# A change to a kernel

A Trainium2 kernel in raw Bass. Each change is traced through the code before it is run; then its result is given, and at the end why.

## The inputs

From the reference program:

~~~python
kernel_name = 'mk_gnn_preln_d1_gnn_r8_646952'
_drawn_inputs = setup_inputs
def setup_inputs(seed: int=0):
    np.random.seed(seed)
    _w = jnp.asarray
    def _rec_inputs():
        import jax
        import jax.numpy as jnp
        _gk = jax.random.key(seed)
        x = -0.000202 + 1 * jax.random.normal(jax.random.fold_in(_gk, 1), (12500, 64), jnp.float32)
        src = jax.random.randint(jax.random.fold_in(_gk, 2), (200000,), 0, 12500, jnp.int32)
        dst = jax.random.randint(jax.random.fold_in(_gk, 3), (200000,), 0, 12500, jnp.int32)
        _o = jnp.argsort(dst, stable=True)
        src = src[_o]
        dst = dst[_o]
        edge_attr_64 = -8.16379e-05 + 0.999858 * jax.random.normal(jax.random.fold_in(_gk, 12), (200000, 64), jnp.float32)
        return (x, src, dst, edge_attr_64)
    x, src, dst, edge_attr_64 = _rec_inputs()
    def _L0_gnn_setup():
        import jax, jax.numpy as jnp
        import numpy as np
        N_NODES = 12500
        N_EDGES = 200000
        IN_SIZE = 64
        OUT_SIZE = 64
        N_HEADS = 2
        NEG_SLOPE = 0.2
        BN_EPS = 1e-05
        key = jax.random.key(seed)
        ks = jax.random.split(key, 8)
        atom = jax.random.normal(ks[0], (N_NODES, IN_SIZE), dtype=jnp.float32)
        bond = jax.random.normal(ks[1], (N_EDGES, IN_SIZE), dtype=jnp.float32)
        W = jax.random.normal(ks[2], (IN_SIZE, OUT_SIZE * N_HEADS), dtype=jnp.float32) * 0.1
        attn_l = jax.random.normal(ks[3], (N_HEADS, OUT_SIZE), dtype=jnp.float32) * 0.1
        attn_r = jax.random.normal(ks[4], (N_HEADS, OUT_SIZE), dtype=jnp.float32) * 0.1
        bn_gamma = jnp.ones((OUT_SIZE,), dtype=jnp.float32)
        bn_beta = jnp.zeros((OUT_SIZE,), dtype=jnp.float32)
        src = jax.random.randint(ks[5], (N_EDGES,), 0, N_NODES, dtype=jnp.int32)
        dst = jax.random.randint(ks[6], (N_EDGES,), 0, N_NODES, dtype=jnp.int32)
        return {'atom': atom, 'bond': bond, 'W': W, 'attn_l': attn_l, 'attn_r': attn_r, 'bn_gamma': bn_gamma, 'bn_beta': bn_beta, 'src': src, 'dst': dst}
    _L0_gnn_all = _L0_gnn_setup()
    _L0_gnn_in = {k: v for k, v in _L0_gnn_all.items() if k in ('W', 'attn_l', 'attn_r', 'bn_gamma', 'bn_beta')}
    del _L0_gnn_all
    return {'x': x, 'src': src, 'dst': dst, 'edge_attr_64': edge_attr_64, 'L0_gnn_W': _L0_gnn_in['W'], 'L0_gnn_attn_l': _L0_gnn_in['attn_l'], 'L0_gnn_attn_r': _L0_gnn_in['attn_r'], 'L0_gnn_bn_gamma': _L0_gnn_in['bn_gamma'], 'L0_gnn_bn_beta': _L0_gnn_in['bn_beta']}
def setup_inputs(seed=0):
    import zlib
    import numpy as np
    out = dict(_drawn_inputs(seed))
    spreads = {'L0_gnn_bn_gamma': (1.0, 0.2), 'L0_gnn_bn_beta': (0.0, 0.1)}
    factors = {}
    for name, (base, spread) in spreads.items():
        noise = np.random.default_rng([zlib.crc32(name.encode()), seed]).standard_normal(out[name].shape)
        drawn = base * np.exp(spread * noise) if base else spread * noise
        out[name] = jnp.asarray(drawn.astype(out[name].dtype))
    for name, factor in factors.items():
        out[name] = (out[name] * factor).astype(out[name].dtype)
    return out
~~~

## The kernel

This version passes the check below. Parts that the changes do not touch are left out, as marked.

~~~python
import concourse.bass as bass
from concourse import mybir
from contextlib import ExitStack
N, E, F, H = 12500, 200000, 64, 2
P = 128
EPP = 2
GROUP = P * EPP
WIN = 32
CG = 16
CT = CG * EPP
NQ = 4
GQ, TQ = CG // NQ, CT // NQ
RAW = 2
CHUNK = CG * GROUP
NCH = -(-E // CHUNK)
# ... lines 16 to 27 left out
NP_, NB = 125, 100
assert NP_ * NB == N
PS = (0, 112, 125)
EW_ROWS = 12512
F1 = F + 1
BIG = 1.0e37
NEG_SLOPE, LN_EPS, BN_EPS = 0.2, 1e-5, 1e-5
# ... lines 35 to 37 left out
assert E % GT == 0 and N % GT == 0
NR = 2
ZBL = NP_ * NR
# ... lines 41 to 46 stand in the diff
def gnn_kernel(nc, x, src, dst, ea, w_l, gb_l, first_l, src_l, dst_l, dst_pad, base_l, base_q, ea_t, out):
    f32, i32 = mybir.dt.float32, mybir.dt.int32
    ALU, ACT, AX = mybir.AluOpType, mybir.ActivationFunctionType, mybir.AxisListType
    def view(ap, dims, off=0):
        return bass.AP(ap.tensor, ap.offset + off, [list(ap.ap[0])] + [list(d) for d in dims])
    with ExitStack() as ctx:
        def sb(name, shape, dt=f32):
            return ctx.enter_context(nc.sbuf_tensor(name, shape, dt))
        def sem(name):
            return ctx.enter_context(nc.semaphore(name))
# ... lines 57 to 59 left out
        state_tab = nc.dram_tensor("state_tab", (N, SROW), f32, kind="Internal").ap()
        acc = sb("acc", [P, H, NACC])
        accf = acc[:, :, :].rearrange("p h n -> p (h n)")
        GS, ES, BS = CT * FH, CT * F1, CG // 2 * GROUP
        XR = GS + ES + BS
        work = sb("work", [P, XR + NZ * NR * F])
        assert XR <= NZ * NR * F and (NCH - 1) % 2 == 0
        gat = [view(work[:, :], [[CG * FH, EPP], [FH, CG], [1, FH]], i * XR) for i in range(2)]
# ... lines 68 to 74 stand in the diff
        ohT = ohT_i[:, :, :].bitcast(f32)
        srcI = sb("srcI", [P, NCH, EPP, CG], i32)
        rel_i = sb("rel_i", [P, NCH, EPP, CG], i32)
# ... lines 78 to 81 left out
        elh = sb("elh", [P, 2, EPP, H, CG])
        raw_mv = sb("raw_mv", [P, 2, EPP, CG])
        ident = sb("ident", [P, P])
        ones = sb("ones", [P, P])
# ... lines 86 to 96 left out
        gb = sb("gb", [P, 2])
# ... lines 98 to 118 left out
        fmax = sb("fmax", [1, H, 1])
        fdif = sb("fdif", [1, H])
# ... lines 121 to 133 stand in the diff
        hrow = view(accf, [[FH, NB], [1, FH]], 2 * NB * F)
        o = 2 * NB * F + NB * FH
        drw_i = view(accf, [[GW, RG], [1, GW]], o).bitcast(i32)
        erg = view(accf, [[WIN * H, RG], [1, WIN * H]], o + RG * GW)
        taken = [o + RG * GW + RG * WIN * H]
# ... lines 139 to 154 left out
        odd = view(accf, [[GROUP, RG], [1, GROUP]], NB * F + RG * H * P)[0:RP]
        assert RG * (H * P + GROUP) <= NB * F
        odd_n, wide = lend(2), lend(RG)
        ln_a, ln_b, er = lend(NB), lend(NB), lend(NB, H)
# ... lines 159 to 165 stand in the diff
        bases = lend(NGP)[BP:BP + 1].bitcast(i32)
        CLEAR = [(taken[0], H * NACC), (0, NB * F), (NB * F, 2 * NB * F), (2 * NB * F, taken[0])]
# ... lines 168 to 185 left out
        pt = [ctx.enter_context(nc.psum_tensor(f"pt{i}", [P, 512], f32)) for i in range(2)]
        p_s = ctx.enter_context(nc.psum_tensor("p_s", [P, 512], f32))
        p_m = ctx.enter_context(nc.psum_tensor("p_m", [P, 512], f32))
        p_r = ctx.enter_context(nc.psum_tensor("p_r", [P, 512], f32))
        p_q = ctx.enter_context(nc.psum_tensor("p_q", [P, 512], f32))
        po = [ctx.enter_context(nc.psum_tensor(f"po{i}", [P, 512], f32)) for i in range(2)]
# ... lines 192 to 201 left out
        wb_ps = p_q[:, 0:H * F]
        far_m, far_r = (p_q[:, H * F + i * CT:H * F + (i + 1) * CT].rearrange("p (j g) -> p j g", j=EPP) for i in range(2))
        out_banks = [pt[0], pt[1], p_m, p_r, p_q, po[0], po[1]]
# ... lines 205 to 211 stand in the diff
        src_in = sem("src_in")
        dst_in = sem("dst_in")
# ... lines 214 to 220 left out
        gat_in = [[sem(f"gat_in{q}_{k}") for k in range(NQ)] for q in range(2)]
# ... lines 222 to 225 left out
        xres_in = sem("xres_in")
        out_in = sem("out_in")
        const_ok = sem("const_ok")
        ident_ok = sem("ident_ok")
# ... lines 230 to 253 left out
        v_steps = sem("v_steps")
        e_ok = sem("e_ok")
# ... lines 256 to 259 left out
        elh_ok = sem("elh_ok")
# ... lines 261 to 273 left out
        scaled_ok = sem("scaled_ok")
        sums_made = sem("sums_made")
        sums_added = sem("sums_added")
        z_made = sem("z_made")
        z_ok = sem("z_ok")
        zT_made = sem("zT_made")
        zT_ok = sem("zT_ok")
        bn_step = sem("bn_step")
        bn_sum = sem("bn_sum")
        bn_root = sem("bn_root")
        root_warm = sem("root_warm")
        bn_ok = sem("bn_ok")
        z_normed = sem("z_normed")
        z_back = sem("z_back")
        y_ok = sem("y_ok")
# ... lines 289 to 314 left out
        r_kept = sem("r_kept")
        tln_rep = view(accf, [[1, RG * H * P]], NB * F)
        def base_regs(c, g0, g1):
            return list(nc.values_load_multi_w_load_instructions(
                bases[0:1, c * CG + g0:c * CG + g1], engines=[mybir.EngineType.DVE], min_val=0, max_val=N,
                skip_runtime_bounds_check_because="bases was clamped to [0, N] when it was made")[1])
# ... lines 321 to 327 stand in the diff
        def gathers_upto(c, k):
            return sum(len(tiles_of(i, k)) for i in range(c % 2, c + 1, 2))
        def if_flag(eng, which):
            eng.wait_ge(flag_ok, 1)
# ... lines 332 to 338 stand in the diff
        def z_seen(c):
            return list(range(z_upto(c - 2), z_upto(c - 1)))
        HT = [(i, min(i + 4, NB // EPP)) for i in range(0, NB // EPP, 4)]
        HT_OF = [[n for n, (i, _) in enumerate(HT) if b0 <= i * EPP < b1] for b0, b1 in QS]
        assert all(EPP * HT[n][1] <= b1 for ns, (_, b1) in zip(HT_OF, QS) for n in ns)
        def hT(n):
            return view(onehot[:, :, :], [[NP_, 4], [1, NP_]], (n % 2) * 4 * P)
# ... lines 346 to 351 stand in the diff
            sp.dma_start(srcI[:, 0:RAW], src_l[:, 0:RAW]).then_inc(src0_in, 16)
            sp.dma_start(first[0:RP], first_l[:, :]).then_inc(first_in, 16)
            sp.dma_start(srcI[:, RAW:NCH], src_l[:, RAW:NCH]).then_inc(src_in, 16)
            sp.dma_start(drw_i[0:RP], bass.AP(dst_pad.tensor, 1, [[GROUP, RP], [RP * GROUP, RG], [1, GW]])).then_inc(drw_in, 16)
            def load_bond(c):
                if c >= 2:
                    sp.wait_ge(bond_turned, NQ * (c - 1))
                    sp.wait_ge(bond_scored, c - 1)
                sp.dma_start(bt[c % 2], ea_t[c]).then_inc(bt_in[c % 2], 16)
            def load_dst(c):
                if c >= 1:
                    sp.wait_ge(er_added, c)
                for a in range(CG // NB4):
                    sp.dma_start(ohT_i[a * WIN:(a + 1) * WIN, :, :].rearrange("p b e -> p (b e)"),
                                 bass.AP(dst_pad.tensor, 1 + c * CHUNK + a * NB4 * GROUP, [[0, WIN], [1, NB4 * GROUP]])).then_inc(near_in, 16)
# ... lines 367 to 374 left out
            for a in range(CG // NB4):
                sp.dma_start(base_4[a * WIN:(a + 1) * WIN].rearrange("p c b -> p (c b)"),
                             bass.AP(base_q.tensor, a * NCH * NB4, [[0, WIN], [1, NCH * NB4]])).then_inc(base_in, 16)
# ... lines 378 to 381 left out
            for p0, p1 in zip(PS, PS[1:]):
                sp.dma_start(er_tab[0:N * H].rearrange("(p b) -> p b", b=NB * H)[p0:p1],
                             er[p0:p1].rearrange("p b h -> p (b h)")).then_inc(ertab_in, 16)
            sp.dma_start(er_tab[N * H:(EW_ROWS + WIN) * H].rearrange("(p e) -> p e", p=1), zrow[:, :]).then_inc(ertab_in, 16)
            sp.wait_ge(ertab_in, 48)
            sp.dma_start(er_win[:, :], bass.AP(er_tab.tensor, 0, [[H, EW_ROWS], [1, WIN * H]])).then_inc(erwin_in, 16)
            sp.wait_ge(hrow_ok, len(QS))
            for p0, p1 in zip(PS, PS[1:]):
                sp.dma_start(h_tab.rearrange("(p b) f -> p b f", b=NB)[p0:p1], hrow[p0:p1]).then_inc(htab_in, 16)
            for c in range(1, NCH):
                if c >= 2:
# ... lines 393 to 401 stand in the diff
                             ).then_inc(q_cleared, 16)
                with sp.Fori(0, E // GT) as i:
# ... lines 404 to 410 left out
                with sp.Fori(0, N // GT) as b:
                    sp.wait_ge(q_state_turned, b + 1)
# ... lines 413 to 421 stand in the diff
        @block.gpsimd
        def _(pool):
            nc.gpsimd.iota(part_i[:, :], [[1, 1]], base=0, channel_multiplier=1).then_inc(const_ok, 1)
            nc.gpsimd.memset(ident[:, :], 0.0).then_inc(const_ok, 1)
            nc.gpsimd.iota(iota_i[:, :], [[1, WIN]], base=0, channel_multiplier=0).then_inc(const_ok, 1)
            pool.wait_ge(const_ok, 3)
            nc.gpsimd.affine_select(out=ident[:, :], in_=ident[:, :], compare_op=ALU.not_equal, fill=1.0, base=0,
                                    pattern=[[-1, P]], channel_multiplier=1).then_inc(ident_ok, 1)
# ... lines 430 to 434 left out
            def gather(c, k):
                q = c % 2
                if c >= 2:
                    pool.wait_ge(e_ok, NQ * (c - 2) + k + 1)
# ... lines 439 to 454 left out
            pool.wait_ge(src_in, 16)
            pool.wait_ge(htab_in, 32)
# ... lines 457 to 463 stand in the diff
                    pool.sem_clear(producer)
                at = bass.IndirectOffsetOnAxis
                pool.wait_ge(q_init, 1)
                nc.gpsimd.affine_select(out=g_below, in_=ones[0:GT, 0:GT], compare_op=ALU.is_gt, fill=0.0, base=0,
                                        pattern=[[-1, GT]], channel_multiplier=1).then_inc(q_free, 1)
                pool.wait_ge(q_cleared, 16)
                with pool.Fori(0, E // GT) as i:
                    wait_for(q_src, 16)
                    pool.indirect_dma_start(out=g_h, out_offset=None, in_=h_tab,
                                            in_offset=at(ap=g_src, axis=0)).then_inc(q_h, 16)
                    wait_for(q_dst, 16)
                    pool.indirect_dma_start(out=g_er, out_offset=None, in_=er_tab.rearrange("(n h) -> n h", h=H),
                                            in_offset=at(ap=g_dst, axis=0)).then_inc(q_er, 16)
                    pool.indirect_dma_start(out=g_old, out_offset=None, in_=state_tab,
                                            in_offset=at(ap=g_dst, axis=0)).then_inc(q_old, 16)
                    wait_for(q_new, 1)
                    pool.indirect_dma_start(out=state_tab, out_offset=at(ap=g_to, axis=0), in_=g_new, in_offset=None,
                                            bounds_check=N - 1, oob_is_err=False).then_inc(q_stored, 16)
# ... lines 482 to 484 left out
        def _(act):
            act.dma_start(wall[:, :, :], w_l[:, :, :]).then_inc(w_in, 16)
            act.dma_start(gb[:, :], gb_l[:, :]).then_inc(w_in, 16)
# ... lines 488 to 491 left out
            def square(i):
                b0, b1 = QS[i]
                act.wait_ge(ln_centred, i + 1)
                nc.scalar.activation(xln[0:NP_, b0:b1], tln[0:NP_, b0:b1], ACT.Square).then_inc(ln_squared, 1)
            def root(i):
                b0, b1 = QS[i]
                act.wait_ge(ln_var, i + 1)
                nc.scalar.activation(ln_b[0:NP_, b0:b1], ln_a[0:NP_, b0:b1], ACT.Sqrt).then_inc(ln_root, 1)
# ... lines 500 to 505 left out
            def keep_h(i):
                b0, b1 = QS[i]
                act.wait_ge(h_ok, i + 1)
                nc.scalar.activation(hrow[0:NP_, b0:b1, 0:F], xln[0:NP_, b0:b1], ACT.Copy).then_inc(hrow_ok, 1)
            def raw_squares(c):
# ... lines 511 to 513 left out
                nc.scalar.activation(g_var, g_var, ACT.Sqrt).then_inc(raw_root, 1)
# ... lines 515 to 532 left out
            for a, b in CLEAR[0:2]:
                nc.scalar.activation(accf[0:F1, a:b], view(zero1[0:F1, :], [[0, b - a]]), ACT.Copy).then_inc(acc_zeroed, 1)
            raw_squares(1)
# ... lines 536 to 548 stand in the diff
                    act.wait_ge(open_all, c)
                nc.scalar.activation(fexp[:, :], fdif[:, :], ACT.Exp).then_inc(open_exp, 1)
# ... lines 551 to 554 left out
                if c == 0:
                    act.wait_ge(lent_free, 1)
                    act.wait_ge(htab_in, 32)
                    act.wait_ge(ertab_in, 48)
# ... lines 559 to 579 stand in the diff
            def z_block(b, made, kept):
                before = [a for a in range(b) if z_bank(a) is z_bank(b)]
                if before:
                    pe.wait_ge(kept, before[-1] + 1)
                for r in range(NR):
                    for hd in range(H):
                        c0 = (r * H + hd) * F1
                        m = mm(z_bank(b)[0:NP_, c0:c0 + F1], view(acc[0:F1, hd, 0:1], [[NR, NP_]], b * ZBL + r),
                               wz[:, hd, :], start=True, stop=True)
                m.then_inc(made, 1)
            def z_turn(b, read, turned):
                pe.wait_ge(read, b + 1)
                nc.tensor.transpose(z_turned(b), zn[0:NP_, b % 2].rearrange("p r f -> p (r f)"), ident[0:NP_, 0:NP_]
                                    ).then_inc(turned, 1)
            def er_table():
                for n, (i0, i1) in enumerate(HT):
                    pe.wait_ge(h_ok, 1 + [n in ns for ns in HT_OF].index(True))
# ... lines 597 to 612 left out
            pe.wait_ge(ident_ok, 1)
# ... lines 614 to 618 left out
            def turn(c, k):
# ... lines 620 to 622 left out
                if n >= 2:
                    pe.wait_ge(e_ok, n - 1)
# ... lines 625 to 642 left out
            def far_scores(c):
                pe.wait_ge(elh_ok, NQ * (c + 1))
                for j in range(EPP):
                    m = mm(sT_ps[:, j * P:(j + 1) * P], elh[:, c % 2, j, :, :].rearrange("p h g -> p (h g)"), ident[:, :],
                           start=False, stop=True, skip_group_check=True)
                m.then_inc(scores_made, 1)
# ... lines 649 to 655 left out
            mm(odd_ps, ones[0:RP, :], odd_n[0:RP, 0:1], start=True, stop=True).then_inc(odd_sum, 1)
            pe.wait_ge(erg_spread, 1)
            pe.wait_ge(e_ok, NQ)
            for g in range(RG):
                if g >= 2:
                    pe.wait_ge(own_ok, g - 1)
                for hd in range(H):
                    m = mm(pt[g % 2][:, hd * RP:(hd + 1) * RP], tln_rep[0:RP, (g * H + hd) * P:(g * H + hd + 1) * P],
                           ident[0:RP, 0:RP], start=True, stop=True)
                m.then_inc(erg_turned, 1)
# ... lines 666 to 683 stand in the diff
                    for b in new_z:
                        pe.wait_ge(sums_added, 2 * c)
                        z_block(b, z_made, zT_ok)
                pe.wait_ge(scans_ok, c + 1)
                mm(row_ps, ones[0:R2, 0:1], ends[:, :, :].rearrange("p i r -> p (i r)"), start=True, stop=True
                   ).then_inc(ends_turned, 1)
                if RAW <= c + 1 < NCH:
# ... lines 691 to 694 left out
                for i, t in enumerate((cin, cout)):
                    m = mm(cc_ps[:, i:i + 1], t[:, :, :].rearrange("p h g -> p (h g)"), ones[0:1, 0:1],
# ... lines 697 to 699 left out
                mm(fb_ps, ones[0:1, 0:F1], fexp[:, :], start=True, stop=True).then_inc(open_all, 1)
                pe.wait_ge(p_ok, c + 1)
                for j in range(EPP):
                    m = nc.tensor.transpose(p_e[:, :, j, :], pT[:, j * P:(j + 1) * P], ident[0:R2, 0:R2])
# ... lines 704 to 714 stand in the diff
                    for g in range(g0, g1):
                        for j in range(EPP):
                            m = mm(bank[0:F1, (g % 8) * H * WIN:(g % 8 + 1) * H * WIN], edge[c % 2][:, j, g, :],
                                   scaled[:, j * CG + g, :, :].rearrange("p h w -> p (h w)"),
                                   start=(j == 0), stop=(j == EPP - 1))
                    m.then_inc(sums_made, 1)
                if RAW <= c + 1 < NCH:
# ... lines 722 to 732 stand in the diff
                       start=True, stop=True).then_inc(q_scores, 1)
                    pe.wait_ge(q_terms, i + 1)
                    mm(p_m[0:GT, 0:H * F1], g_same, g_u.rearrange("p h f -> p (h f)"),
                       start=True, stop=True).then_inc(q_sum, 1)
                pe.sem_inc(q_state_turned, 1)
                with pe.Fori(0, N // GT) as b:
                    pe.wait_ge(q_state_in, b * 16 + 16)
                    pe.wait_ge(q_state_ok, b + 1)
                    for hd in range(H):
                        m = mm(p_r[0:F1, hd * GT:(hd + 1) * GT], g_old[:, H + hd * F1:H + (hd + 1) * F1],
                               ident[0:GT, 0:GT], start=True, stop=True)
                    m.then_inc(q_state_turned, 1)
                pe.wait_ge(q_done, 1)
# ... lines 746 to 765 stand in the diff
            v = nc.vector
            done = [v_steps, 0]
            def step(ins):
                done[1] += 1
                ins.then_inc(done[0], 1)
                dve.wait_ge(done[0], done[1])
            def also(ins):
                done[1] += 1
                ins.then_inc(done[0], 1)
            def signal(s):
                dve.sem_inc(s, 1)
            step(v.memset(ones[:, :], 1.0))
# ... lines 778 to 780 left out
            step(v.memset(wpair[:, :, :, :], 0.0))
            step(v.memset(own[:, :, :], 0.0))
# ... lines 783 to 788 stand in the diff
                step(v.memset(edge[q][:, :, :, F:F1], 1.0))
            def make_e(c, k):
                q, g = c % 2, slice(GQ * k, GQ * (k + 1))
                dve.wait_ge(gat_in[q][k], 16 * gathers_upto(c, k))
                v.tensor_copy(elh[:, q, :, :, g], view(gat[q], [[CG * FH, EPP], [1, H], [FH, GQ]], GQ * k * FH + F)
                              ).then_inc(elh_ok, 1)
                dve.wait_ge(bond_turned, NQ * c + k + 1)
                v.tensor_tensor(edge[q][:, :, g, 0:F], gat[q][:, :, g, 0:F],
                                pt[k % 2][:, :].rearrange("p (j g f) -> p j g f", j=EPP, g=GQ), ALU.add
                                ).then_inc(e_ok, 1)
# ... lines 799 to 818 left out
            def centre(i):
                b0, b1 = QS[i]
# ... lines 821 to 826 left out
            def variance(i):
                b0, b1 = QS[i]
# ... lines 829 to 832 left out
            def normed(i):
                b0, b1 = QS[i]
# ... lines 835 to 907 left out
            def make_onehot(c):
                step(v.tensor_tensor(onehot[:, :, :], view(iota, [[0, CT], [1, WIN]]),
                                     view(rel[:, c], [[1, CT], [0, WIN]]), ALU.is_equal))
            def make_near(c):
# ... lines 912 to 914 left out
                v.tensor_tensor(er_st[:, :, :, :], view(er_own[:, c], [[H, NB4], [1, H], [0, CG]]),
                                view(own[:, :, :], [[CG, NB4], [0, H], [1, CG]]), ALU.mult).then_inc(near_ok, 1)
# ... lines 917 to 936 left out
            for g in range(RG):
                dve.wait_ge(erg_turned, g + 1)
                for r in range(CG // NB4):
                    w = slice(r * WIN, (r + 1) * WIN)
                    step(v.tensor_copy(er_own[w, g * CR:(g + 1) * CR], view(pt[g % 2][w, :], [[CG, CR], [1, NB4], [RP, H]],
                                                                            r * NB4)))
                signal(own_ok)
            make_near(0)
            signal(lent_free)
# ... lines 946 to 956 stand in the diff
                step(v.tensor_tensor(n, view(z, [[H * F1, NR], [F1, H], [1, F]]),
# ... lines 958 to 982 stand in the diff
                step(v.tensor_tensor_scan(view(bw, [[-1, GROUP]], GROUP - 1), view(pen[:, :], [[-1, GROUP]], GROUP),
                                          view(sL, [[-1, GROUP]], GROUP - 1), -BIG, ALU.add, ALU.max))
                v.tensor_tensor(ends[:, 0:2, :], view(ident[0:R2, :], [[0, 2], [1, R2]]),
                                view(scans[:, :], [[1, 2], [0, R2]], GROUP - 1), ALU.mult).then_inc(scans_ok, 1)
                step(v.tensor_tensor(mx[:, :], fw, bw, ALU.max))
                if RAW <= c + 1 < NCH:
                    make_e(c + 1, 0)
# ... lines 990 to 1001 left out
                step(v.tensor_tensor(cout[:, :, :], head_in[:, :, 1:CG + 1],
                                     rows[:, CONNB, :].rearrange("p (h g) -> p h g", h=H), ALU.add))
                signal(carry_ok)
                step(v.tensor_tensor(fmax[:, :, :], cin[:, :, 0:1], head_in[:, :, 0:1], ALU.max))
                step(v.tensor_tensor(fdif[:, :], cin[:, :, 0], fmax[:, :, 0], ALU.subtract))
                signal(open_diff)
                dve.wait_ge(carry_turned, c + 1)
                step(v.tensor_copy(cc[:, :], cc_ps))
                step(v.scalar_tensor_tensor(mx[:, :], pen_first[:, :], cc[:, 0:1], mx[:, :], ALU.add, ALU.max))
# ... lines 1011 to 1027 stand in the diff
                    penalties(c + 1)
                if c == 0:
                    dve.wait_ge(acc_zeroed, len(CLEAR))
                dve.wait_ge(open_all, c + 1)
                at = acc[0:F1, :, bass.ds(base[0], 1)]
                step(v.tensor_tensor(at, at, fb_ps.unsqueeze(2), ALU.mult))
                for g in range(sums_of(c)[-1][1]):
                    for i, (g0, _) in enumerate(sums_of(c)):
                        if g == g0:
                            dve.wait_ge(sums_made, 2 * c + i + 1)
                    at = acc[0:F1, :, bass.ds(base[g], WIN)]
                    w0 = (g % 8) * H * WIN
                    step(v.tensor_tensor(at, at, po[g // 8][0:F1, w0:w0 + H * WIN].rearrange("p (h w) -> p h w", h=H),
# ... lines 1041 to 1051 stand in the diff
                run(v.memset(g_init[:, H:SROW], 0.0))
                run(v.memset(g_e[:, F:F1], 1.0))
                signal(q_init)
                with dve.Fori(0, E // GT) as i:
# ... lines 1056 to 1092 left out
                    for hd in range(H):
                        c0 = H + hd * F1
                        run(v.scalar_tensor_tensor(g_new[:, c0:c0 + F1], g_old[:, c0:c0 + F1], g_ex[:, H + hd:H + hd + 1],
                                                   p_m[0:GT, hd * F1:(hd + 1) * F1], ALU.mult, ALU.add))
                    signal(q_new)
                signal(q_state_ok)
                dve.wait_ge(zT_ok, NZ)
                with dve.Fori(0, N // GT) as b:
                    dve.wait_ge(q_state_turned, b + 2)
                    run(v.tensor_copy(acc[0:F1, :, bass.ds(b * GT, GT)],
                                      p_r[0:F1, 0:H * GT].rearrange("p (h n) -> p h n", h=H)))
# ... lines 1104 to 1136 stand in the diff
                step(v.scalar_tensor_tensor(xres[0:NP_, b0:b1], view(out_banks[n % len(out_banks)][0:NP_, :],
                                                                     [[NR * F, b1 - b0], [1, NR * F]]), 0.0,
                                            xres[0:NP_, b0:b1], ALU.max, ALU.add))
                signal(y_ok)
# ... lines 1141 to 1176 left out
~~~

## The check

Each version is built for the chip and then run in the instruction-level simulator with its race detector on. The run must end, and the outputs must be finite and agree with the reference within bounds. A version can fail by a data race, a semaphore race, a deadlock, NaN or inf, wrong values, a read of memory that it has not written, or a refusal by the build. The simulator fills memory that was never written with NaN and refuses most reads of bytes that still belong to an earlier tile.

## Change 1, to the kernel above

~~~diff
--- before.py
+++ after.py
@@ -41,6 +41,7 @@
 NZ = N // ZBL
 assert NZ * ZBL == N
 LAG = 2
+BN6 = 6
 ZIN = NZ - 1
 def z_upto(c):
     return max(0, min(c - LAG + 1 + 2 * (c == NCH - 1), ZIN))
@@ -68,7 +69,7 @@
         edge = [view(work[:, :], [[CG * F1, EPP], [F1, CG], [1, F1]], i * XR + GS) for i in range(2)]
         bt = [view(work[:, :], [[GROUP, CG // 2], [1, GROUP]], i * XR + GS + ES) for i in range(2)]
         xres = view(work[:, :], [[NR * F, NZ], [1, NR * F]], XR)
-        zT = view(accf, [[ZBL, NZ], [1, NP_]])
+        zT = view(accf, [[NP_, NZ], [1, NP_]])
         onehot = sb("onehot", [P, CT, WIN])
         scaled = sb("scaled", [P, CT, H, WIN])
         ohT_i = sb("ohT_i", [P, NB4, GROUP], i32)
@@ -121,13 +122,13 @@
         fexp = sb("fexp", [1, H])
         rden = sb("rden", [P, NR, H])
         zw = sb("zw", [P, NR, H, F])
-        zd = sb("zd", [P, NR, F])
         zn = sb("zn", [P, 2, NR, F])
-        zz = sb("zz", [P, NR, F])
-        col = sb("col", [P, 6])
-        MU, VAR, STD, REC, SCALE, SHIFT = (slice(i, i + 1) for i in range(6))
-        zmean = sb("zmean", [P, NR, F])
-        zdev = sb("zdev", [P, NR, F])
+        stats = sb("stats", [P, NZ, BN6])
+        fold = sb("fold", [P, 2, P])
+        eps1 = sb("eps1", [P, 1])
+        col = sb("col", [P, 9])
+        BOTH, MU, AVG, DEV, VAR, STD, SCALE, SHIFT = (slice(a, b) for a, b in ((0, 2), (2, 3), (3, 4), (4, 5), (5, 6), (6, 7),
+                                                                              (7, 8), (8, 9)))
         xln = view(accf, [[F, NB], [1, F]])
         tln = view(accf, [[F, NB], [1, F]], NB * F)
         GW = GROUP + 1
@@ -159,7 +160,6 @@
         g_mean, g_var = raw_mv[:, 0], raw_mv[:, 1]
         base_b, base_4 = lend(NGP).bitcast(i32), lend(NCH, NB4).bitcast(i32)
         prod = view(scaled[:, :, :, :], [[CG * F, EPP], [F, CG], [1, F]])
-        mu = scaled[:, 0, :, :].rearrange("p h w -> p (h w)")
         due = lend(3, NCH - LAG)[BP:BP + 1]
         due_all = lend(NCH - LAG).bitcast(i32)
         due_i = due_all[BP:BP + 1]
@@ -205,7 +205,7 @@
         QS = [(0, 24), (24, 48), (48, 72), (72, 100)]
         TURN = [(b, min(b + 4, NZ)) for b in range(0, NZ, 4)]
         AFF = [(0, 4), (4, 8), (8, 16), (16, 24), (24, 36), (36, NZ)]
-        OUT = [(0, 16), (16, 32), (32, 44), (44, NZ)]
+        OUT = [(0, 4), (4, 16), (16, 28), (28, 40), (40, NZ)]
         x_in = [sem(f"x_in{i}") for i in range(len(QS))]
         w_in = sem("w_in")
         src0_in = sem("src0_in")
@@ -321,7 +321,10 @@
         def groups_in(c):
             return min(CG, NGR - c * CG)
         def sums_of(c):
-            return [(0, 8), (8, groups_in(c))]
+            if c < NCH - 1:
+                return [(0, 8), (8, CG)]
+            return [(g, min(g + 4, groups_in(c))) for g in range(0, groups_in(c), 4)]
+        SUMS = 2 * (NCH - 1) + len(sums_of(NCH - 1))
         def tiles_of(c, k):
             return [(j, g) for g in range(k * GQ, (k + 1) * GQ) for j in range(EPP)
                     if (c * CG + g) * GROUP + j * P < E]
@@ -332,7 +335,7 @@
             r = nc.values_load(flag, engines=[which], min_val=0, max_val=1)
             return eng.If(r != 0)
         def z_bank(b):
-            return {NZ - 4: po[0], NZ - 3: po[1], NZ - 1: po[0]}.get(b, p_q)
+            return {NZ - 4: po[0], NZ - 3: pt[0], NZ - 1: po[0]}.get(b, p_q)
         assert z_upto(NCH - 2) == NZ - 4
         def z_turned(b):
             return z_bank(b)[:, NR * H * F1:NR * H * F1 + NP_]
@@ -346,6 +349,7 @@
         def ht_bank(n):
             return view(pt[n % 2][:, :], [[NP_, 4], [1, NP_]])
         ENG = mybir.EngineType
+        y_rows = out.rearrange("(p b r) f -> p b (r f)", p=NP_, r=NR)
         block = ctx.enter_context(nc.Block())
         @block.sync
         def _(sp):
@@ -393,9 +397,10 @@
                     load_bond(c)
                 load_dst(c)
             sp.wait_ge(sums_made, 2 * (NCH - 1))
+            sp.wait_ge(elh_ok, NQ * NCH)
             for p0, p1 in zip(PS, PS[1:]):
-                sp.dma_start(xres[p0:p1], x.rearrange("(b p r) f -> p b (r f)", p=NP_, r=NR)[p0:p1]).then_inc(xres_in, 16)
-            sp.wait_ge(sums_added, 2 * NCH)
+                sp.dma_start(xres[p0:p1], x.rearrange("(p b r) f -> p b (r f)", p=NP_, r=NR)[p0:p1]).then_inc(xres_in, 16)
+            sp.wait_ge(sums_added, SUMS)
             with if_flag(sp, ENG.SP):
                 sp.wait_ge(q_init, 1)
                 sp.dma_start(state_tab.rearrange("(p b) c -> p b c", p=GT), view(g_init, [[0, N // GT], [1, SROW]])
@@ -413,9 +418,7 @@
                     sp.dma_start(g_old, state_tab[bass.ds(b * GT, GT), :]).then_inc(q_state_in, 16)
             for i, (b0, b1) in enumerate(OUT):
                 sp.wait_ge(y_ok, 1 + [t1 for _, t1 in TURN].index(b1))
-                for p0, p1 in zip(PS, PS[1:]):
-                    sp.dma_start(out.rearrange("(b p r) f -> p b (r f)", p=NP_, r=NR)[p0:p1, b0:b1],
-                                 xres[p0:p1, b0:b1]).then_inc(out_in, 16)
+                sp.dma_start(y_rows[0:PS[1], b0:b1], xres[0:PS[1], b0:b1]).then_inc(out_in, 16)
             sp.wait_ge(htab_in, 32)
             sp.wait_ge(erwin_in, 16)
             sp.wait_ge(out_in, 32 * len(OUT))
@@ -457,7 +460,7 @@
             for c in range(RAW, NCH):
                 for k in range(NQ):
                     gather(c, k)
-            pool.wait_ge(sums_added, 2 * NCH)
+            pool.wait_ge(sums_added, SUMS)
             with if_flag(pool, ENG.Pool):
                 def wait_for(producer, count):
                     pool.wait_ge(producer, count)
@@ -536,13 +539,12 @@
             def z_keep(b, turned, kept):
                 act.wait_ge(turned, b + 1)
                 nc.scalar.activation(zT[:, b, :], z_turned(b), ACT.Copy).then_inc(kept, 1)
-            for c in range(NCH):
+            def chunk(c):
                 if c == NCH - 1:
                     z_keep(NZ - 5, zT_made, zT_ok)
-                    z_keep(NZ - 4, zT_made, zT_ok)
                 act.wait_ge(scores_made, c + 1)
                 nc.scalar.activation(s_raw[:, :], sT_ps, ACT.Copy).then_inc(scores_ok, 1)
-                for b in z_seen(c) if c < NCH - 1 else [NZ - 3]:
+                for b in z_seen(c) if c < NCH - 1 else [NZ - 4]:
                     z_keep(b, zT_made, zT_ok)
                 act.wait_ge(open_diff, c + 1)
                 if c:
@@ -559,21 +561,31 @@
                     for a, b in CLEAR[2:]:
                         nc.scalar.activation(accf[0:F1, a:b], view(zero1[0:F1, :], [[0, b - a]]), ACT.Copy
                                              ).then_inc(acc_zeroed, 1)
-            z_keep(NZ - 2, zT_made, zT_ok)
-            z_keep(NZ - 1, zT_made, zT_ok)
+            def closing():
+                chunk(NCH - 1)
+                for b in range(NZ - 3, NZ):
+                    z_keep(b, zT_made, zT_ok)
+            for c in range(NCH - 1):
+                chunk(c)
             with if_flag(act, ENG.Activation):
+                closing()
                 with act.Fori(0, E // GT) as i:
                     act.wait_ge(q_diff, i + 1)
                     nc.scalar.activation(g_ex, g_dif, ACT.Exp).then_inc(q_exp, 1)
                 for b in range(NZ):
                     z_keep(b, r_turned, r_kept)
+            with act.Else():
+                closing()
             nc.scalar.activation(fexp[:, 0:1], ones[0:1, 0:1], ACT.Sqrt).then_inc(root_warm, 1)
-            act.wait_ge(bn_step, 3)
-            nc.scalar.activation(col[:, STD], col[:, VAR], ACT.Sqrt).then_inc(bn_root, 1)
+            act.wait_ge(bn_step, 2)
+            nc.scalar.activation(col[:, STD], col[:, VAR], ACT.Sqrt, bias=eps1[:, :]).then_inc(bn_root, 1)
             act.wait_ge(bn_ok, 1)
             for b0, b1 in AFF:
-                nc.scalar.activation(zT[:, b0:b1, :], zT[:, b0:b1, :], ACT.Identity, bias=col[:, SHIFT],
-                                     scale=col[:, SCALE]).then_inc(z_normed, 1)
+                part_z = view(accf, [[NZ, NP_], [1, b1 - b0]], b0)
+                nc.scalar.activation(part_z, part_z, ACT.Identity, bias=col[:, SHIFT], scale=col[:, SCALE]).then_inc(z_normed, 1)
+            for i, (b0, b1) in enumerate(OUT):
+                act.wait_ge(y_ok, 1 + [t1 for _, t1 in TURN].index(b1))
+                act.dma_start(y_rows[PS[1]:NP_, b0:b1], xres[PS[1]:NP_, b0:b1]).then_inc(out_in, 16)
         @block.tensor
         def _(pe):
             mm = nc.tensor.matmul
@@ -666,18 +678,19 @@
             near_scores(0)
             for k in range(NQ):
                 turn(1, k)
-            for c in range(NCH):
+            def chunk(c):
                 new_z = range(z_upto(c - 1), z_upto(c)) if c >= LAG else range(0)
                 if c == NCH - 1:
                     pe.wait_ge(sums_added, 2 * c)
                     z_block(NZ - 4, z_made, zT_ok)
+                    z_turn(NZ - 5, z_ok, zT_made)
+                    pe.wait_ge(e_ok, NQ * c + NQ - 1)
                     z_block(NZ - 3, z_made, zT_ok)
-                    z_turn(NZ - 5, z_ok, zT_made)
+                far_scores(c)
+                for b in z_seen(c) if c < NCH - 1 else [NZ - 4]:
+                    z_turn(b, z_ok, zT_made)
+                if c == NCH - 1:
                     z_block(NZ - 2, z_made, zT_ok)
-                    z_turn(NZ - 4, z_ok, zT_made)
-                far_scores(c)
-                for b in z_seen(c) if c < NCH - 1 else [NZ - 3]:
-                    z_turn(b, z_ok, zT_made)
                 if RAW <= c + 1 < NCH:
                     turn(c + 1, 0)
                 if c < NCH - 1:
@@ -704,11 +717,13 @@
                 m.then_inc(p_turned, 1)
                 if RAW <= c + 1 < NCH:
                     turn(c + 1, 2)
-                pe.wait_ge(scaled_ok, c + 1)
+                if c == NCH - 1:
+                    z_turn(NZ - 3, z_ok, zT_made)
+                    pe.wait_ge(zT_ok, NZ - 3)
                 pe.wait_ge(e_ok, NQ * (c + 1))
-                if c == NCH - 1:
-                    pe.wait_ge(zT_ok, NZ - 2)
-                for g0, g1 in sums_of(c):
+                for i, (g0, g1) in enumerate(sums_of(c)):
+                    if g0 == 0 or c == NCH - 1:
+                        pe.wait_ge(scaled_ok, c + 1 + i)
                     if c and g0 % 8 == 0:
                         pe.wait_ge(sums_added, 2 * (c - 1) + g0 // 8 + 1)
                     bank = po[g0 // 8]
@@ -722,11 +737,16 @@
                     turn(c + 1, 3)
                 if c + 1 < NCH:
                     near_scores(c + 1)
-            z_turn(NZ - 2, z_ok, zT_made)
-            pe.wait_ge(sums_added, 2 * NCH)
-            z_block(NZ - 1, z_made, zT_ok)
-            z_turn(NZ - 1, z_ok, zT_made)
+            def closing():
+                chunk(NCH - 1)
+                pe.wait_ge(sums_added, SUMS)
+                z_block(NZ - 1, z_made, zT_ok)
+                z_turn(NZ - 2, z_ok, zT_made)
+                z_turn(NZ - 1, z_ok, zT_made)
+            for c in range(NCH - 1):
+                chunk(c)
             with if_flag(pe, ENG.PE):
+                closing()
                 with pe.Fori(0, E // GT) as i:
                     pe.wait_ge(q_diag, i + 1)
                     mm(p_s[0:GT, 0:H * GT], ones[0:GT, 0:GT], g_diag.rearrange("p h e -> p (h e)"),
@@ -746,20 +766,18 @@
                 for b in range(NZ):
                     z_block(b, r_made, r_kept)
                     z_turn(b, r_ok, r_turned)
-            every, mean, dev = p_s[:, 0:F], p_s[:, F:F + 1], p_s[:, F + 1:F + 2]
-            pairs = zz[0:NP_].rearrange("p r f -> p (r f)")
+            with pe.Else():
+                closing()
             pe.wait_ge(bn_step, 1)
-            mm(every, ones[0:NP_, :], zz[0:NP_, 0, :], start=True, stop=True)
-            mm(mean, pairs, ones[0:NP_, 0:1], start=True, stop=True).then_inc(bn_sum, 1)
-            pe.wait_ge(bn_step, 2)
-            mm(dev, pairs, ones[0:NP_, 0:1], start=True, stop=True).then_inc(bn_sum, 1)
+            mm(p_s[:, 0:2], fold[:, 0, :], col[:, BOTH], start=True, stop=True)
+            mm(p_s[:, 2:3], fold[:, 1, :], col[:, 0:1], start=True, stop=True).then_inc(bn_sum, 1)
             for n, (b0, b1) in enumerate(TURN):
                 pe.wait_ge(z_normed, 1 + [b0 < a1 for _, a1 in AFF].index(True))
                 if n >= len(out_banks):
                     pe.wait_ge(y_ok, n - len(out_banks) + 1)
                 for b in range(b0, b1):
                     m = nc.tensor.transpose(out_banks[n % len(out_banks)][0:NP_, (b - b0) * NR * F:(b - b0 + 1) * NR * F],
-                                            zT[:, b, :], ident[:, :])
+                                            view(accf, [[NZ, NP_]], b), ident[:, :])
                 m.then_inc(z_back, 1)
         @block.vector
         def _(dve):
@@ -783,6 +801,7 @@
             for r in range(CG // NB4):
                 step(v.memset(view(own[r * WIN:(r + 1) * WIN, 0, :], [[CG + 1, NB4]], r * NB4), 1.0))
             step(v.memset(wz[:, :, :], 0.0))
+            step(v.memset(eps1[:, :], BN_EPS))
             step(v.memset(tail_in[:, :, 0:1], -BIG))
             step(v.memset(head_in[:, :, CG:CG + 1], -BIG))
             for q in range(2):
@@ -946,11 +965,14 @@
             normalise(1)
             for k in range(NQ):
                 make_e(1, k)
-            step(v.memset(zmean[:, :, :], 0.0))
-            step(v.memset(zdev[:, :, :], 0.0))
+            dve.wait_ge(ident_ok, 1)
+            step(v.tensor_tensor(fold[:, 0, :].rearrange("p (r f) -> p r f", r=NR), view(ident[:, :], [[0, NR], [1, F]]),
+                                 view(ident[:, :], [[0, NR], [1, F]], F), ALU.add))
+            step(v.tensor_scalar(fold[:, 0, :], fold[:, 0, :], 1.0 / NR, None, ALU.mult))
+            step(v.tensor_tensor(fold[:, 1, :], ident[:, :], fold[:, 0, :], ALU.subtract))
             def z_block(b, made, read, turned):
                 z = z_bank(b)[0:NP_, :]
-                n, zb, d = zw[0:NP_], zn[0:NP_, b % 2], zd[0:NP_]
+                n, zb = zw[0:NP_], zn[0:NP_, b % 2]
                 dve.wait_ge(made, b + 1)
                 step(v.tensor_scalar(rden[0:NP_], view(z, [[H * F1, NR], [F1, H]], F), 1e-30, float(H), ALU.max, ALU.mult))
                 step(v.reciprocal(rden[0:NP_], rden[0:NP_]))
@@ -958,25 +980,27 @@
                                      view(rden[0:NP_, 0, :], [[H, NR], [1, H], [0, F]]), ALU.mult))
                 if b >= 2:
                     dve.wait_ge(turned, b - 1)
-                step(v.tensor_tensor(zb, n[:, :, 0, :], n[:, :, 1, :], ALU.add))
-                signal(read)
-                step(v.tensor_tensor(d, zb, zmean[0:NP_], ALU.subtract))
-                step(v.scalar_tensor_tensor(zmean[0:NP_], d, 1.0 / (b + 1), zmean[0:NP_], ALU.mult, ALU.add))
-                step(v.tensor_tensor(n[:, :, 0, :], zb, zmean[0:NP_], ALU.subtract))
-                step(v.tensor_tensor(d, d, n[:, :, 0, :], ALU.mult))
-                step(v.tensor_tensor(zdev[0:NP_], zdev[0:NP_], d, ALU.add))
-            for c in range(NCH):
-                zs = z_seen(c)
-                if c == NCH - 1:
-                    zs += range(z_upto(c - 1), z_upto(c))
-                    while len(zs) > 2:
-                        z_block(zs.pop(0), z_made, z_ok, zT_made)
-                if c >= RAW:
+                v.tensor_tensor(zb, n[:, :, 0, :], n[:, :, 1, :], ALU.add).then_inc(read, 1)
+            def z_stat(b, kept):
+                dve.wait_ge(kept, b + 1)
+                also(v.bn_stats(stats[:, b, :], zT[:, b, :]))
+            def chunk(c):
+                last = c == NCH - 1
+                if last:
+                    make_onehot(c)
+                    base = base_regs(c, 0, CG)
+                    make_e(c, NQ - 2)
+                    z_block(NZ - 4, z_made, z_ok, zT_made)
+                    z_stat(NZ - 5, zT_ok)
                     make_e(c, NQ - 1)
-                if zs:
-                    z_block(zs.pop(0), z_made, z_ok, zT_made)
-                make_onehot(c)
-                base = base_regs(c, 0, 4)
+                    z_block(NZ - 3, z_made, z_ok, zT_made)
+                else:
+                    if c >= RAW:
+                        make_e(c, NQ - 1)
+                    for b in z_seen(c):
+                        z_block(b, z_made, z_ok, zT_made)
+                    make_onehot(c)
+                    base = base_regs(c, 0, 4)
                 dve.wait_ge(scores_ok, c + 1)
                 step(v.scalar_tensor_tensor(sL, s_raw[:, :], NEG_SLOPE, s_raw[:, :], ALU.mult, ALU.max))
                 also(v.tensor_tensor_scan(fw, pen[:, 0:GROUP], sL, -BIG, ALU.add, ALU.max))
@@ -1011,17 +1035,28 @@
                 step(v.scalar_tensor_tensor(mx[:, :], pen_last[:, :], cc[:, 1:2], mx[:, :], ALU.add, ALU.max))
                 v.tensor_tensor(sdif[:, :], sL, mx[:, :], ALU.subtract).then_inc(diff_ok, 1)
                 also(v.tensor_copy(tail_in[:, :, 0:1], tail_in[:, :, CG:CG + 1]))
-                base += base_regs(c, 4, 8)
+                if not last:
+                    base += base_regs(c, 4, 8)
                 dve.wait_ge(p_turned, c + 1)
                 if c:
                     dve.wait_ge(sums_made, 2 * c)
-                v.tensor_tensor(scaled[:, :, :, :], view(onehot[:, :, :], [[WIN, CT], [0, H], [1, WIN]]),
-                                view(p_m[:, 0:H * CT], [[1, CT], [CT, H], [0, WIN]]), ALU.mult).then_inc(scaled_ok, 1)
-                base += base_regs(c, 8, CG)
+                if last:
+                    for g0, g1 in sums_of(c):
+                        for j in range(EPP):
+                            t0, n = j * CG + g0, g1 - g0
+                            part_ok = v.tensor_tensor(scaled[:, t0:t0 + n, :, :], view(onehot[:, t0:t0 + n, :], [[WIN, n], [0, H], [1, WIN]]),
+                                                      view(p_m[:, t0:t0 + 1], [[1, n], [CT, H], [0, WIN]]), ALU.mult)
+                        part_ok.then_inc(scaled_ok, 1)
+                else:
+                    v.tensor_tensor(scaled[:, :, :, :], view(onehot[:, :, :], [[WIN, CT], [0, H], [1, WIN]]),
+                                    view(p_m[:, 0:H * CT], [[1, CT], [CT, H], [0, WIN]]), ALU.mult).then_inc(scaled_ok, 1)
+                    base += base_regs(c, 8, CG)
                 if c + 1 < NCH:
                     make_near(c + 1)
-                for b in zs:
-                    z_block(b, z_made, z_ok, zT_made)
+                if c == NCH - 2:
+                    z_block(NZ - 5, z_made, z_ok, zT_made)
+                for b in z_seen(c) if not last else []:
+                    z_stat(b, zT_ok)
                 if RAW <= c + 1 < NCH:
                     make_e(c + 1, 1)
                 if c + 1 < NCH:
@@ -1041,11 +1076,22 @@
                                          ALU.add))
                     if g + 1 in [g1 for _, g1 in sums_of(c)]:
                         signal(sums_added)
-                    if g == 7 and RAW <= c + 1 < NCH:
+                    if g == 7 and RAW <= c + 1 < NCH - 1:
                         make_e(c + 1, 2)
-            for b in range(ZIN, NZ):
-                z_block(b, z_made, z_ok, zT_made)
+            def closing():
+                chunk(NCH - 2)
+                chunk(NCH - 1)
+                z_block(NZ - 2, z_made, z_ok, zT_made)
+                z_stat(NZ - 4, zT_ok)
+                z_stat(NZ - 3, zT_ok)
+                z_block(NZ - 1, z_made, z_ok, zT_made)
+                z_stat(NZ - 2, zT_ok)
+                z_stat(NZ - 1, zT_ok)
+            for c in range(NCH - 2):
+                chunk(c)
+            reached = done[1]
             with if_flag(dve, ENG.DVE):
+                closing()
                 def run(_):
                     dve.drain()
                 run(v.memset(g_init[:, 0:H], -BIG))
@@ -1104,33 +1150,24 @@
                     signal(q_state_ok)
                 signal(q_done)
                 usual, done[:] = list(done), [r_steps, 0]
-                step(v.memset(zmean[:, :, :], 0.0))
-                step(v.memset(zdev[:, :, :], 0.0))
                 for b in range(NZ):
                     z_block(b, r_made, r_ok, r_turned)
+                    z_stat(b, r_kept)
+                dve.wait_ge(done[0], done[1])
                 done[:] = usual
-            def over_r(t):
-                step(v.tensor_tensor(zz[0:NP_], view(t[0:NP_, 0], [[0, NR], [1, F]]), view(t[0:NP_, 1], [[0, NR], [1, F]]),
-                                     ALU.add))
-                signal(bn_step)
-            over_r(zmean)
-            dm = zd[0:NP_]
+            done[1] = reached
+            with dve.Else():
+                closing()
+            dve.wait_ge(done[0], done[1])
+            v.bn_aggr(col[:, BOTH], stats[:, :, :].rearrange("p b s -> p (b s)")).then_inc(bn_step, 1)
             dve.wait_ge(bn_sum, 1)
-            also(v.tensor_scalar(col[:, MU], p_s[:, F:F + 1], 1.0 / ZBL, None, ALU.mult))
-            step(v.tensor_scalar(mu, p_s[:, 0:F], 1.0 / ZBL, None, ALU.mult))
-            step(v.tensor_tensor(dm, zmean[0:NP_], view(mu[0:NP_], [[0, NR], [1, F]]), ALU.subtract))
-            step(v.tensor_tensor(dm, dm, dm, ALU.mult))
-            step(v.scalar_tensor_tensor(zdev[0:NP_], dm, float(NZ), zdev[0:NP_], ALU.mult, ALU.add))
-            over_r(zdev)
-            dve.wait_ge(bn_sum, 2)
-            step(v.tensor_scalar(col[:, VAR], p_s[:, F + 1:F + 2], 1.0 / N, BN_EPS, ALU.mult, ALU.add))
-            signal(bn_step)
+            step(v.tensor_copy(col[:, 2:5], p_s[:, 0:3]))
+            v.scalar_tensor_tensor(col[:, VAR], col[:, DEV], col[:, DEV], col[:, AVG], ALU.mult, ALU.add).then_inc(bn_step, 1)
+            step(v.tensor_scalar(col[:, MU], col[:, MU], -1.0, None, ALU.mult))
             dve.wait_ge(bn_root, 1)
-            step(v.reciprocal(col[:, REC], col[:, STD]))
-            step(v.tensor_tensor(col[:, SCALE], col[:, REC], gb[:, 0:1], ALU.mult))
-            step(v.tensor_tensor(col[:, REC], col[:, MU], col[:, SCALE], ALU.mult))
-            step(v.tensor_tensor(col[:, SHIFT], gb[:, 1:2], col[:, REC], ALU.subtract))
-            signal(bn_ok)
+            step(v.reciprocal(col[:, SCALE], col[:, STD]))
+            step(v.tensor_tensor(col[:, SCALE], col[:, SCALE], gb[:, 0:1], ALU.mult))
+            v.scalar_tensor_tensor(col[:, SHIFT], col[:, SCALE], col[:, MU], gb[:, 1:2], ALU.mult, ALU.add).then_inc(bn_ok, 1)
             dve.wait_ge(xres_in, 32)
             for n, (b0, b1) in enumerate(TURN):
                 dve.wait_ge(z_back, n + 1)
~~~

### Trace

1. Hunks in order.
- `BN6 = 6`.
- `zT` block stride in `accf` goes from `ZBL` (250) to `NP_` (125).
- `zd`, `zz`, `zmean`, `zdev`, `mu` go; `stats`, `fold`, `eps1` and a 9-column `col` come.
- `OUT` has five ranges. `sums_of` cuts the last chunk in fours; `SUMS` is new.
- `z_bank(NZ - 3)` moves from `po[1]` to `pt[0]`.
- `y_rows` and the `xres` load use `(p b r)`; SP waits on `elh_ok`; stores split between SP and ACT.
- SP and Pool wait `sums_added >= SUMS`.
- ACT, PE, DVE: last chunks move into `closing()` under If and Else; z blocks are reordered.
- BN goes to `bn_stats`, `bn_aggr` and two `fold` matmuls; affine and back-transposes read stride `NZ`.

2. Numbers. GROUP 256, CHUNK 4096, NCH 49, ZBL 250, NZ 50, ZIN 49. 200000/256 gives 782 groups, so `groups_in(48)` = 14 if NGR is that count (its line is left out). `sums_of(48)` = (0,4), (4,8), (8,12), (12,14); SUMS = 96 + 4 = 100. `z_upto(c)` = c − 1, `z_upto(48)` = 49; `z_seen(c)` = [c − 3].

3. Layout. `z_block(b)` on PE reads nodes b·250 + 2p' + r. `z_keep` puts `zT[r·64+f, b·125 + p']`. The back-transpose reads `view(accf, [[NZ, NP_]], b)`: column p·50 + b, whose node is 2(p·50 + b) + r. `(p b r)` gives node p·100 + 2b + r. They agree. The affine view `[[NZ, NP_], [1, b1 - b0]]` covers columns p·50 + b for b in its range; for TURN (16,20), `b0 < a1` first holds at (16,24), which covers it.

4. Does the packed `zT` overwrite `acc` that is still needed? Block b writes columns [125b, 125b + 125), below 125(b+1) ≤ 250(b+1). These are head-0 nodes of blocks up to b/2, whose matmuls precede `z_turn(b)` on PE, and `z_keep` waits on `turned`. In the fallback loop the same holds with `r_turned`. The refill of `acc` follows `dve.wait_ge(zT_ok, NZ)` and, on DVE itself, the `z_stat` reads; the draining `run` calls lie between them.

5. DVE block order. Chunks 3..47 do blocks 0..44 through `z_seen`; chunk 47 adds 45; chunk 48 does 46, 47; `closing` does 48, 49. `z_stat` covers 0..44, 45, then 46..49: all 50 rows of `stats` are written before `bn_aggr`, which follows `dve.wait_ge(done[0], done[1])`. `make_e(48, k)`: k = 0, 1 in chunk 47, k = 2, 3 in chunk 48, since `c + 1 < NCH - 1` drops the old k = 2 call. Sixteen... corrected: four calls, in order, so `e_ok` ends at 196.

6. Deadlock in chunk 47? DVE `z_block(45)` needs `z_made >= 46`. PE issues block 45 in its chunk 47 after `sums_added >= 94` and `zT_ok >= 45` (bank `p_q`, previous user 44). ACT keeps 44 in chunk 47 after PE's `z_turn(44)`, which needs DVE's block 44 from the head of chunk 47. All lie earlier. `z_stat(44)` needs the same `zT_ok >= 45`. No cycle.

7. Chunk 48 on PE. `z_block(46)` in `po[0]` waits `sums_added >= 96`, so DVE has drained the bank. `z_turn(45)`, then `e_ok >= 195`, then `z_block(47)` into `pt[0]`. `make_e(48, 2)` is the last reader of `pt[k % 2]` = `pt[0]` and gives the 195th increment; it comes first in DVE's chunk and needs `bond_turned >= 195`, from `turn(48, 2)` in PE's chunk 47. DVE `z_block(46)` needs `zT_made >= 45`, `z_stat(45)` needs ACT's opening `z_keep(45)`. `far_scores(48)` needs `elh_ok >= 196` from `make_e(48, 3)`, which follows those. `z_turn(46)` needs `z_ok >= 47`, given. `z_block(48)` on `p_q` waits `zT_ok >= 46`. The chain resolves.

8. Bank conflicts. `po[0]`: DVE read of z(46) precedes `z_turn(46)` (`z_ok`), ACT's read follows `zT_made >= 47`, and the sums wait `pe.wait_ge(zT_ok, NZ - 3)` = 47. `pt[0]`: `z_turn(47)` waits `z_ok >= 48`; ACT keeps it in `closing`; DVE no longer reads it. `p_q`: `z_stat` reads SBUF only. Block 49 waits `sums_added >= 100` and `zT_ok >= 47`.

9. Four-part sums. Part 0 writes `po[0]` columns 0..255, part 1 writes 256..511 of the same bank. DVE reads part 0 after `dve.wait_ge(sums_made, 2 * c + i + 1)` = 97. What holds PE's part 1 back? Its waits are `scaled_ok >= c + 1 + i` = 50 and, only `if c and g0 % 8 == 0`, `sums_added`. With g0 = 4 the second is skipped. DVE issues all four `scaled` parts before its add loop, so `scaled_ok` reaches 52 before the first add. PE therefore writes `po[0]` columns 256..511, partitions 0..64, while DVE may read columns 0..255, same partitions. Likewise part 3 (g0 = 12) against the adds of groups 8..11 in `po[1]`. The Trainium skill, "PSUM — Partial Sum Buffer", states that two engines on one bank and quadrant collide even at disjoint columns. No printed wait closes this: a bank conflict. The earlier code used one whole bank per part.

10. Counting on `scaled_ok`. 48 increments come from chunks 0..47; each part adds one on its j = 1 instruction. The j = 0 instruction carries no increment and relies on in-order completion on DVE's FIFO queue. The waits 49..52 match.

11. `make_onehot(48)` now opens the chunk; its prior reader, `scaled` of chunk 47, is followed by many stepped DVE instructions. `zn` add: `then_inc(read)` sits on the instruction; the next write of `zw` follows a stepped `tensor_scalar`.

12. If/Else counts. `done[1] = reached` rewinds so both branches count `v_steps` alike and end at one value. `if_flag` waits `flag_ok` earlier now, DVE before chunk 47; the producer of `flag_ok` is left out.

13. BN. `fold[:,0]` is ½ where q ≡ p mod 64, so the first matmul gives MU and AVG in columns 2, 3; `I − fold` gives DEV in column 4. VAR = DEV² + AVG is the pooled variance, equal on both halves. SHIFT = SCALE·(−MU) + β. `bn_step` 1 and 2 match PE and ACT. The second `start=True` in `p_s` clears bits, not data. Blocks hold 125 values, an odd count; how `bn_aggr` weighs them the Trainium skill does not say.

14. Stores. Five SP and five ACT DMAs give 160 = `32 * len(OUT)`. OUT ends 4, 16, 28, 40, 50 are all TURN ends.

15. Ranking. Counts, layout and waits close. The printed fault is step 9: PE writes and DVE reads of `po[0]`, then `po[1]`, unordered within the bank though byte-disjoint, on the normal path in chunk 48. A value error from BN would come later and is not shown. The forecast is a data race by bank conflict.

Verdict before the run: it fails with a data race (chance of passing: 42 in 100).

### Result

The version failed with a data race.

~~~text
PsumBankConflict: PSUM bank conflict (core 0): DVE READ(po0) and the earlier PE WRITE(po0) both use PSUM bank 6, partitions 0-31, and nothing orders them: the earlier instruction is PE instruction #3677 and engine DVE is only synchronized with PE instructions through #3669.
Prior Instruction I-11510 :  PE Matmult out=[dt.float32@po0_set+448:[[512, 65], [1, 64]]] in=[dt.float32@scaled_set+1472:[[2048, 128], [1, 64]], dt.float32@work_set+3607:[[12640, 128], [1, 65]]] start_tensor_calc=False stop_tensor_calc=True tile_size=(128, 128) tile_position=(0, 0)  update:S[sums_made]++1
Current Instruction I-24015 : DVE TensorTensor wait:S[sums_made]>=97 out=[dt.float32@acc_set:R[DVE_tmp_24011][[25064, 65], [12532, 2], [1, 32]]] in=[dt.float32@acc_set:R[DVE_tmp_24011][[25064, 65], [12532, 2], [1, 32]], dt.float32@po0_set:[[512, 65], [1, 64]]] op=AluOpType.add  update:S[v_steps]++1
~~~

## Trying a fix

Step 9 of the trace found this fault. The prior matmul, at `po0_set+448`, writes group 7 in part (4, 8); the DVE add, released by `S[sums_made]>=97`, reads group 0 in part (0, 4). PE is known only through #3669, while #3677 writes the same bank. The (8, 12) and (12, 14) parts repeat it in `po[1]`, so each bank needs one wait.

~~~diff
--- before.py
+++ after.py
@@ -1068,7 +1068,6 @@
                 step(v.tensor_tensor(at, at, fb_ps.unsqueeze(2), ALU.mult))
                 for g in range(sums_of(c)[-1][1]):
-                    for i, (g0, _) in enumerate(sums_of(c)):
-                        if g == g0:
-                            dve.wait_ge(sums_made, 2 * c + i + 1)
+                    if g % 8 == 0:
+                        dve.wait_ge(sums_made, 2 * c + sum(a < g + 8 for a, _ in sums_of(c)))
                     at = acc[0:F1, :, bass.ds(base[g], WIN)]
                     w0 = (g % 8) * H * WIN
~~~

In chunk 48 the adds now wait for 98 before `po[0]` and for 100 before `po[1]`; earlier chunks keep 2c + 1 and 2c + 2. PE needs no add of chunk 48 to finish its four parts, since all `scaled` parts are issued before the adds, so no cycle appears. Part-wise scaling and `SUMS` stay. The remaining risk is a fault hidden later, in the closing blocks, the If and Else counts, or the batch-norm statistics. Chance of passing: 77 in 100.

The patched version passed the check.

The run confirms that one `sums_made` wait per bank clears the conflict and that nothing behind it fails the check; the patched version was not run on a chip. The patch cures the fault. It gives up the overlap of one part's adds with the next part's matmuls in the same bank, while the four-part scaling stays. The wait for `po[1]` was never tested alone.

## Why change 1 failed

The rule that decides the case comes from the Trainium skill, "PSUM — Partial Sum Buffer": software must order two engines on one bank and quadrant, even at disjoint columns. Before the change, `sums_of` returned one part per bank, so the wait for a part also covered its bank's last matmul. By that page a chip is harmed too when the accesses overlap: status 1004 and wrong reads (not run).

The trace in hindsight. Step 9 decided it, with the right bank, wait value 97 and skipped wait. Its second case, part 3 against groups 8..11 in `po[1]`, was not reached in the failing run; the patched version orders it with a wait for 100.

Step 7 says `make_e(48, 2)` "comes first in DVE's chunk"; `make_onehot(c)` and `base_regs` precede it. The chain it traces still holds.

Step 2 assumed NGR = 782 and step 12 lacked the producer of `flag_ok`; both lines are left out. The patched version keeps the BN code and the early `if_flag`, so the doubts of steps 12 and 13 close for the simulator only, on the path that the check's inputs take.

To carry over. When matmul output is handed from PE to DVE or ACT in smaller parts, recompute the PSUM bank of each part. If two parts share a bank and quadrant, the read of the first must be ordered against the writes of the second, disjoint columns or not.
